# A change to a kernel

A Trainium2 kernel in Tile. Each change is traced through the code before it is run; then its result is given, and at the end why.

## The inputs

The reference program's inputs, by name, type and shape:

~~~text
x: float32 [64, 128, 28, 28]
L0_conv_w1: float32 [128, 128, 3, 3]
L0_conv_w2: float32 [128, 128, 3, 3]
L0_conv_mask2: float32 [128, 128, 3, 3]
L0_conv_gamma1: float32 [128]
L0_conv_beta1: float32 [128]
L0_conv_gamma2: float32 [128]
L0_conv_beta2: float32 [128]
L1_conv_Wq: float32 [16, 128]
L1_conv_bq: float32 [16]
L1_conv_Wk: float32 [16, 128]
L1_conv_bk: float32 [16]
L1_conv_Wv: float32 [128, 128]
L1_conv_bv: float32 [128]
L1_conv_gamma: float32 [1]
L2_conv_norm_w: float32 [128]
L2_conv_norm_b: float32 [128]
L2_conv_W_in: float32 [320, 128]
L2_conv_conv_w: float32 [160, 4]
L2_conv_conv_b: float32 [160]
L2_conv_W_x: float32 [56, 160]
L2_conv_W_dt: float32 [160, 8]
L2_conv_b_dt: float32 [160]
L2_conv_A_log: float32 [160, 24]
L2_conv_D: float32 [160]
L2_conv_W_out: float32 [128, 160]
L2_conv_fusion_w: float32 [128, 128]
L2_conv_scale: float32 [1]
L3_conv_in_proj_w: float32 [64, 16]
L3_conv_conv_w: float32 [32, 4]
L3_conv_conv_b: float32 [32]
L3_conv_x_proj_w: float32 [33, 32]
L3_conv_dt_proj_w: float32 [32, 1]
L3_conv_dt_proj_b: float32 [32]
L3_conv_A_log: float32 [32, 16]
L3_conv_D: float32 [32]
L3_conv_out_proj_w: float32 [16, 32]
L3_conv_gn_gamma: float32 [128]
L3_conv_gn_beta: float32 [128]
~~~

## The kernel

This version passes the check below. Parts that the changes do not touch are left out, as marked.

~~~python
from contextlib import ExitStack
import concourse.bass as bass
import concourse.tile as tile
from concourse import bass_isa, mybir
from concourse.masks import make_identity
from concourse._compat import with_exitstack
F32 = mybir.dt.float32
BF16 = mybir.dt.bfloat16
AF = mybir.ActivationFunctionType
ALU = mybir.AluOpType
AX = mybir.AxisListType
PSUM = bass.MemoryType.PSUM
DRAM = bass.MemoryType.DRAM
C = 128
HW = 28
T = HW * HW
HT = T // 2
MAGIC = 12582912.0
BN_EPS = 1e-5
VEC = dict(
    gamma1=1, beta1=1, gamma2=1, beta2=1,
    att_gamma=1, bq=1, bk=1,
# ... lines 23 to 31 left out
def columns(widths):
    at, out = 0, {}
    for name, w in widths.items():
        out[name] = (at, at + w)
        at += w
    return out, at
VEC_AT, NVEC = columns(VEC)
PK3_AT, NPK3 = columns(PK3)
PK4_AT, NPK4 = columns(PK4)
TOK_AT = columns(PK4 | PK4_TOK)[0]
def halves(ap):
    return ap.rearrange("p (h x) -> p h x", h=2)
@with_exitstack
def tile_kernel(ctx: ExitStack, tc: tile.TileContext, x, w1t, w2t, m2t, vecs, pk3, pk4, out):
    nc = tc.nc
    NB = x.shape[0]
    cpool = ctx.enter_context(tc.tile_pool(name="cpool", bufs=1))
    dram = ctx.enter_context(tc.tile_pool(name="dram", bufs=1, space=DRAM))
    vec = cpool.tile([C, NVEC], F32, name="vec")
    nc.sync.dma_start(vec, vecs)
    def v(name, i=0, p=C):
        a = VEC_AT[name][0] + i
        return vec[:p, a : a + 1]
    ident = cpool.tile([C, C], F32, name="ident")
    make_identity(nc, ident)
    eps = cpool.tile([C, 1], F32, name="eps")
    nc.vector.memset(eps, BN_EPS)
    x2d = [dram.tile([C, T], F32, name=f"x2d{b}") for b in range(NB)]
    utd = [dram.tile([C, 2, T], F32, name=f"utd{b}") for b in range(NB)]
    ztd = [dram.tile([C, 2, T], F32, name=f"ztd{b}") for b in range(NB)]
    c2d, s2, b2x15 = conv_block(tc, cpool, dram, x, w1t, w2t, m2t, v, eps)
    tables = Tables(tc)
# ... lines 64 to 66 left out
def bn_affine(nc, pool, stats, gamma, beta, unit, eps, name):
    mv = pool.tile([C, 2], F32, name=f"mv{name}")
    nc.vector.bn_aggr(mv, stats.rearrange("p n s -> p (n s)"))
    std = pool.tile([C, 1], F32, name=f"std{name}")
    nc.scalar.activation(std, mv[:, 1:2], AF.Sqrt, bias=eps, scale=unit * unit)
    rstd = pool.tile([C, 1], F32, name=f"rstd{name}")
    nc.vector.reciprocal(rstd, std)
    s = pool.tile([C, 1], F32, name=f"s{name}")
    nc.vector.tensor_scalar(s, rstd, gamma, unit, ALU.mult, ALU.mult)
    ms = pool.tile([C, 1], F32, name=f"ms{name}")
    nc.vector.tensor_mul(ms, mv[:, 0:1], s)
    b15 = pool.tile([C, 1], F32, name=f"b15{name}")
# ... lines 79 to 85 left out
        acc = ps[:, half, :HT].rearrange("p (h w) -> p h w", w=HW)
# ... lines 87 to 97 left out
def conv_block(tc, cpool, dram, x, w1t, w2t, m2t, v, eps):
    nc = tc.nc
    NB = x.shape[0]
    GRP = 2
    c1d = [dram.tile([C, GRP, T], F32, name=f"c1d{b}") for b in range(NB // GRP)]
    c2d = [dram.tile([C, T], F32, name=f"c2d{b}") for b in range(NB)]
    with ExitStack() as ctx:
        wp = ctx.enter_context(tc.tile_pool(name="wq", bufs=1))
        big = ctx.enter_context(tc.tile_pool(name="cv", bufs=3))
        ps = ctx.enter_context(tc.tile_pool(name="cvps", bufs=4, space=PSUM))
        def quantised(name, src, mask, dtype):
            w = wp.tile([C, 9 * C], F32, name="w", tag="wtmp", bufs=2)
            nc.sync.dma_start(w, src)
            if mask is not None:
                m = wp.tile([C, 9 * C], F32, name="m", tag="wtmp2")
                nc.sync.dma_start(m, mask)
                nc.vector.scalar_tensor_tensor(w, m, 0.5, w, ALU.is_gt, ALU.mult)
            t = wp.tile([C, 9 * C], F32, name="t", tag="wtmp3", bufs=2)
            nc.scalar.activation(t, w, AF.Tanh)
            mx = wp.tile([C, 1], F32, name=f"mx{name}")
            nc.vector.tensor_reduce(mx, t, AX.X, ALU.max, apply_absolute_value=True)
            mxa = wp.tile([C, 1], F32, name=f"mxa{name}")
            nc.gpsimd.partition_all_reduce(mxa, mx, C, bass_isa.ReduceOp.max)
            r = wp.tile([C, 1], F32, name=f"r{name}")
# ... lines 122 to 126 left out
            q = wp.tile([C, 9, C], dtype, name=f"q{name}")
# ... lines 128 to 131 left out
        st1 = wp.tile([C, NB * 2, 6], F32, name="st1")
        for g in range(NB // GRP):
            xt = big.tile([C, GRP, T], F32, name="xt")
            nc.sync.dma_start(xt, x[g * GRP : (g + 1) * GRP].rearrange("b c t -> c b t"))
            raw = big.tile([C, GRP, T], F32, name="raw")
            for k in range(GRP):
                acc = ps.tile([C, 2, 512], F32, name="acc")
# ... lines 139 to 144 left out
        s1x15 = wp.tile([C, 1], F32, name="s1x15")
        nc.vector.tensor_scalar(s1x15, s1, 15.0, None, ALU.mult)
        st2 = wp.tile([C, NB * 2, 6], F32, name="st2")
        for g in range(NB // GRP):
            ld = big.tile([C, GRP, T], F32, name="xt")
            nc.sync.dma_start(ld, c1d[g])
            act = big.tile([C, GRP, T], F32, name="act")
            nc.scalar.activation(act, ld, AF.Relu, bias=b1x15, scale=s1x15)
            nc.vector.tensor_scalar(act, act, 15.0, MAGIC, ALU.min, ALU.add)
            qa = big.tile([C, GRP, T], BF16, name="qa")
            nc.vector.tensor_scalar(qa, act, MAGIC, None, ALU.subtract)
            for k in range(GRP):
                acc = ps.tile([C, 2, 512], F32, name="acc")
                conv3x3(nc, acc, q2, qa[:, k, :])
                raw = big.tile([C, T], F32, name="raw2")
# ... lines 160 to 162 left out
                nc.sync.dma_start(c2d[g * GRP + k], raw)
        s2, b2x15 = bn_affine(nc, cpool, st2, v("gamma2"), v("beta2"), 1.0 / 225.0, eps, "2")
    return c2d, s2, b2x15
class Tables:
    def __init__(self, tc):
        self.tc, self.load, self.since = tc, None, []
    def behind(self, ins, others):
        for o in others:
            self.tc.add_manual_dep(
                ins.ins, o.ins.name,
                mybir.DependencyInfo(mybir.DependencyClass.NoSync, mybir.DependencyReason.DATA), reason="table",
            )
    def act(self, *args, **kw):
        ins = self.tc.nc.scalar.activation(*args, **kw)
        if args[2] in (AF.Exp, AF.Ln, AF.Silu):
            if self.load is not None:
                self.behind(ins, [self.load])
            self.since.append(ins)
    def use(self, name):
        ins = self.tc.nc.scalar.preload_act_table_set(name)
        self.behind(ins, self.since or ([] if self.load is None else [self.load]))
        self.load, self.since = ins, []
EXP_LN = "natural_log_exp_and_others"
SILU = "silu_and_others"
def attention_and_mamba(tc, tables, x, c2d, s2, b2x15, x2d, utd, ztd, pk3, pk4, vec, v, ident, eps):
    nc = tc.nc
    act = tables.act
    NB = x.shape[0]
    NT, TP = 7, 112
    NQ, NG = 5, 6
    QT, ET = T // 4, T // 8
    HW2 = HT + ET
    dram = tc.tile_pool(name="dram3", bufs=2, space=DRAM)
    with ExitStack() as ctx:
        dram = ctx.enter_context(dram)
        x1d = [dram.tile([C, T], F32, name=f"x1d{i}", bufs=1) for i in range(4)]
        wp = ctx.enter_context(tc.tile_pool(name="w3", bufs=1))
        pk = wp.tile([C, NPK3], F32, name="pk")
        nc.sync.dma_start(pk, pk3[:, :NPK3])
        def w(name, a=0, b=None, p=C):
            lo, hi = PK3_AT[name]
            return pk[:p, lo + a : (hi if b is None else lo + b)]
        mean_w = wp.tile([C, C], F32, name="mean_w")
        nc.vector.memset(mean_w, 1.0 / C)
        wxc = wp.tile([C, 256], F32, name="wxc")
        wz = wp.tile([C, 256], F32, name="wz")
        nc.sync.dma_start(wz, pk4[:, TOK_AT["Wz"][0] : TOK_AT["Wz"][1]])
        taps = wp.tile([C, 4, 160], F32, name="taps")
        winz = wp.tile([C, 160], F32, name="winz")
        bias = wp.tile([C, 2, 5], F32, name="bias")
        with tc.tile_pool(name="w3t", bufs=1) as tp, tc.tile_pool(name="w3p", bufs=1, space=PSUM) as pp:
            tmp2 = tp.tile([C, 256], F32, name="tmp2")
            nc.sync.dma_start(wxc, pk4[:, TOK_AT["P1"][0] : TOK_AT["P1"][1]])
            nc.sync.dma_start(tmp2, pk4[:, TOK_AT["P2"][0] : TOK_AT["P2"][1]])
            nc.vector.tensor_mul(wxc, wxc, tmp2)
            once = tp.tile([C, 960], F32, name="once")
            nc.sync.dma_start(once, pk3[:, NPK3:])
            cwr = once[:, :640].rearrange("p (k d) -> p k d", k=4)
            win = once[:, 640:]
            nc.vector.tensor_scalar(winz, win[:, 160:], v("norm_w"), None, ALU.mult)
            winx = tp.tile([C, 160], F32, name="winx")
            nc.vector.tensor_scalar(winx, win[:, :160], v("norm_w"), None, ALU.mult)
            nc.vector.tensor_tensor(taps, cwr, winx.unsqueeze(1).broadcast_to([C, 4, 160]), ALU.mult)
            inb_ps = pp.tile([C, 512], F32, name="inb_ps")
            inb = tp.tile([C, 4], F32, name="inb")
            for i, at in enumerate((0, 160)):
                nc.tensor.matmul(
                    inb_ps[:, i : i + 1], lhsT=win[:, at : at + C], rhs=v("norm_b"), start=True, stop=True
                )
                nc.vector.tensor_copy(inb[:, i : i + 1], inb_ps[:, i : i + 1])
            for i, at in enumerate((128, 288)):
                for j in range(4):
                    nc.tensor.matmul(
                        inb_ps[32 * j : 32 * j + 32, 2 + i : 3 + i], lhsT=win[:, at : at + 32], rhs=v("norm_b"),
                        start=True, stop=True,
                    )
                nc.vector.tensor_copy(inb[:, 2 + i : 3 + i], inb_ps[:, 2 + i : 3 + i])
            sums = tp.tile([C, 2, 4], F32, name="sums")
            for i, part in enumerate("AB"):
                nc.vector.tensor_copy(sums[:, i, 0:1], v(f"cw{part}", 0))
                for k in range(1, 4):
                    nc.vector.tensor_add(sums[:, i, k : k + 1], sums[:, i, k - 1 : k], v(f"cw{part}", k))
                nc.vector.tensor_scalar(sums[:, i], sums[:, i], inb[:, 2 * i : 2 * i + 1], None, ALU.mult)
                nc.vector.tensor_add(bias[:, i, 0:1], sums[:, i, 3:4], v(f"cb{part}"))
                nc.vector.tensor_copy(bias[:, i, 1:2], inb[:, 2 * i + 1 : 2 * i + 2])
                for t in range(3):
                    nc.vector.tensor_scalar(
                        bias[:, i, 2 + t : 3 + t], sums[:, i, 2 - t : 3 - t], -1.0, None, ALU.mult
                    )
        p2 = ctx.enter_context(tc.tile_pool(name="p3", bufs=2))
        p1 = ctx.enter_context(tc.tile_pool(name="p3b", bufs=1))
        st = ctx.enter_context(tc.tile_pool(name="st3", bufs=3))
        pss = ctx.enter_context(tc.tile_pool(name="pss3", bufs=1, space=PSUM))
        psb = ctx.enter_context(tc.tile_pool(name="psb3", bufs=2, space=PSUM))
        psh = ctx.enter_context(tc.tile_pool(name="psh3", bufs=1, space=PSUM))
        psy = ctx.enter_context(tc.tile_pool(name="psy3", bufs=1, space=PSUM))
        def wide_psum():
            return pss.tile([C, 2, 512], F32, name="wide")
        def bank():
            return psb.tile([C, 512], F32, name="bank")
        def product(dst, terms):
            for i, (lhsT, rhs) in enumerate(terms):
                nc.tensor.matmul(dst, lhsT=lhsT, rhs=rhs, start=(i == 0), stop=(i == len(terms) - 1))
        def quarters(dst, terms, first=True):
            for i, (lhsT, rhs) in enumerate(terms):
                for j in range(4):
                    nc.tensor.matmul(
                        dst[32 * j : 32 * j + 32], lhsT=lhsT, rhs=rhs[:, j * QT : (j + 1) * QT],
                        start=(first and i == 0), stop=(i == len(terms) - 1), skip_group_check=True,
                    )
        def product_q(dst, h, lhsT, lhsT4, ab):
            nc.tensor.matmul(dst, lhsT=lhsT, rhs=ab[:, h, :HT], start=True, stop=False)
            for k in range(2):
                nc.tensor.matmul(
                    dst[:, k * QT : (k + 1) * QT], lhsT=lhsT4(2 * h + k), rhs=ab[:, :, HT:], start=False, stop=(k == 1)
                )
        def eighths(m):
            return m.rearrange("p (h x) -> p h x", h=2)
        A = wp.tile([C, NG * NQ], F32, name="A")
        a0 = VEC_AT["Alog"][0]
        act(A, vec[:, a0 : a0 + NG * NQ], AF.Exp)
        nc.vector.tensor_scalar(A, A, -1.0, None, ALU.mult)
        fold = wp.tile([C, 32], F32, name="fold")
        for r in range(4):
            nc.vector.tensor_copy(fold[32 * r : 32 * r + 32, :], ident[32 * r : 32 * r + 32, 32 * r : 32 * r + 32])
        def tmp(name, n=T):
            return p2.tile([C, n], F32, name=name, tag="tmp", bufs=9)
        def both(name):
            return p2.tile([C, 2, HW2], F32, name=name, tag="both", bufs=3)
        HALF = [slice(h * HT, (h + 1) * HT) for h in range(2)]
        def attention(b):
            raw = tmp("raw")
            nc.sync.dma_start(raw, c2d[b])
            idn = tmp("idn")
            nc.sync.dma_start(idn, x[b])
            nc.vector.scalar_tensor_tensor(raw, raw, s2, idn, ALU.mult, ALU.add)
            act(raw, raw, AF.Relu, bias=b2x15, scale=15.0)
            nc.vector.tensor_scalar(raw, raw, 15.0, MAGIC, ALU.min, ALU.add)
            x0 = p1.tile([C, T], F32, name="x0")
            nc.vector.tensor_scalar(x0, raw, MAGIC, 1.0 / 15.0, ALU.subtract, ALU.mult)
            acc = wide_psum()
            for h in range(2):
                product(acc[:48, h, :HT], [(w("WqkT"), x0[:, HALF[h]])])
            qt = p1.tile([16, T], F32, name="qt")
            kt = p1.tile([16, T], F32, name="kt")
            act(halves(qt), acc[0:16, :, :HT], AF.Identity, bias=v("bq", p=16))
            k0 = VEC_AT["bk"][0]
            act(halves(kt), acc[32:48, :, :HT], AF.Identity, bias=vec[32:48, k0 : k0 + 1])
            yield
            vt_ps = wide_psum()[:TP]
            for j in range(NT):
                nc.tensor.matmul(
                    vt_ps[:, j // 4, (j % 4) * C : (j % 4 + 1) * C],
                    lhsT=x0[:, j * TP : (j + 1) * TP], rhs=w("WvT"), start=True, stop=True,
                )
            vt = p1.tile([TP, NT, C], F32, name="vt")
            for h, n in ((0, 4), (1, 3)):
                nc.vector.tensor_tensor(
                    vt[:, 4 * h : 4 * h + n, :],
                    vt_ps[:, h, : n * C].rearrange("p (j c) -> p j c", c=C),
                    w("bv", p=TP).unsqueeze(1).broadcast_to([TP, n, C]),
                    ALU.add,
                )
            yield
            x1 = p2.tile([C, T], F32, name="x1", bufs=3)
            rows = {}
            def transposed(i, h, n):
                e, rden, et = rows[i]
                tr = bank()[:TP]
                for j in range(n):
                    nc.tensor.matmul(
                        tr[:, j * TP : (j + 1) * TP], lhsT=e[:, (4 * h + j) * TP : (4 * h + j + 1) * TP],
                        rhs=ident[:TP, :TP], is_transpose=True,
                        start=(j == 0), stop=(j == n - 1), skip_group_check=True,
                    )
                act(et[:, 4 * h : 4 * h + n, :], tr[:, : n * TP].rearrange("p (j c) -> p j c", c=TP), AF.Copy)
            for i in range(NT + 1):
                if i < NT:
                    sc = wide_psum()[:TP]
                    for h in range(2):
                        product(sc[:, h, :HT], [(qt[:, i * TP : (i + 1) * TP], kt[:, HALF[h]])])
                    nmax = p2.tile([TP, 1], F32, name="nmax")
                    nc.vector.tensor_reduce(nmax, sc[:, :, :HT], AX.XY, ALU.max, negate=True)
                if i > 0:
                    transposed(i - 1, 0, 4)
                yield
                if i < NT:
                    e = p2.tile([TP, T], F32, name="e")
                    den = p2.tile([TP, 1], F32, name="den")
                    act(halves(e), sc[:, :, :HT], AF.Exp, bias=nmax, accum_out=den)
                    rden = p2.tile([TP, 1], F32, name="rden")
                    nc.vector.reciprocal(rden, den)
                    rows[i] = e, rden, p1.tile([TP, NT, TP], F32, name="et")
                if i > 0:
                    transposed(i - 1, 1, 3)
                yield
                if i > 0:
                    _, rden, et = rows.pop(i - 1)
                    av = bank()
                    for j in range(NT):
                        nc.tensor.matmul(
                            av[:TP, :C], lhsT=et[:, j, :], rhs=vt[:, j, :], start=(j == 0), stop=(j == NT - 1)
                        )
                    avn = p2.tile([TP, C], F32, name="avn")
                    act(avn, av[:TP, :C], AF.Copy, scale=rden)
                    nc.tensor.matmul(
                        av[:, C : C + TP], lhsT=avn, rhs=ident[:TP, :TP], is_transpose=True,
                        start=True, stop=True, skip_group_check=True,
                    )
                    cols = slice((i - 1) * TP, i * TP)
                    nc.vector.scalar_tensor_tensor(
                        x1[:, cols], av[:, C : C + TP], v("att_gamma"), x0[:, cols], ALU.mult, ALU.add
                    )
                    yield
            nc.sync.dma_start(x1d[b % 4], x1)
            return x1
        ready = []
        def silus(extra=()):
            tables.use(SILU)
            for m in extra:
                act(m, m, AF.Silu)
            for tok, dst in ready:
                act(tok, tok, AF.Silu)
                nc.sync.dma_start(dst, tok)
            ready.clear()
            tables.use(EXP_LN)
        def inputs(x1):
            s = tmp("s")
            swapped = x1.rearrange("p (h w) -> p w h", w=HW)
            s_wh = s.rearrange("p (w h) -> p w h", h=HW)
            act(s[0:32], x1[0:32], AF.Copy)
            act(s[32:64], x1[32:64, ::-1], AF.Copy)
            act(s_wh[64:96], swapped[64:96], AF.Copy)
            act(s_wh[96:128], swapped[96:128, ::-1, ::-1], AF.Copy)
            for h in range(2):
                acc = bank()[:, :HT]
                product(acc, [(mean_w, s[:, HALF[h]])])
                nc.vector.tensor_sub(s[:, HALF[h]], s[:, HALF[h]], acc)
            yield
            sq = tmp("sq")
            act(sq, s, AF.Square)
            for h in range(2):
                acc = bank()[:, :HT]
                product(acc, [(mean_w, sq[:, HALF[h]])])
                act(sq[:, HALF[h]], acc, AF.Ln, bias=eps)
            act(sq, sq, AF.Exp, scale=-0.5)
            yield
            xn = tmp("xn", T + 3)
            nc.gpsimd.memset(xn[:, 0:3], 0.0)
            nc.gpsimd.tensor_tensor(xn[:, 3:], s, sq, ALU.mult)
            yield
            shifted = [xn[:, k : k + T] for k in range(4)]
            u = p2.tile([C, 2, HW2], F32, name="u")
            z = p2.tile([C, 2, HW2], F32, name="z")
            acc = bank()
            quarters(acc[:, :QT], [(taps[:, k, C:], shifted[k]) for k in range(4)])
            quarters(acc[:, QT : 2 * QT], [(winz[:, C:], shifted[3])], first=False)
            act(u[:, :, HT:], eighths(acc[:, :QT]), AF.Identity, bias=bias[:, 1, 0:1])
            act(z[:, :, HT:], eighths(acc[:, QT : 2 * QT]), AF.Identity, bias=bias[:, 1, 1:2])
            nc.gpsimd.tensor_tensor(u[:32, 0, HT : HT + 3], u[:32, 0, HT : HT + 3], bias[:32, 1, 2:5], ALU.add)
            yield
            for h in range(2):
                acc = bank()[:, :HT]
                product(acc, [(taps[:, k, :C], shifted[k][:, HALF[h]]) for k in range(4)])
                act(u[:, h, :HT], acc, AF.Identity, bias=bias[:, 0, 0:1])
                yield
            nc.gpsimd.tensor_tensor(u[:, 0, 0:3], u[:, 0, 0:3], bias[:, 0, 2:5], ALU.add)
            for h in range(2):
                acc = bank()[:, :HT]
                product(acc, [(winz[:, :C], shifted[3][:, HALF[h]])])
                act(z[:, h, :HT], acc, AF.Identity, bias=bias[:, 0, 1:2])
            yield
            silus((u, z))
            yield
            dbc = p1.tile([56, T], F32, name="dbc")
            for h in range(2):
                acc = bank()[:56, :HT]
                product_q(acc, h, w("WxA"), lambda j: w("WxB", j * 56, (j + 1) * 56), u)
                act(dbc[:, HALF[h]], acc, AF.Copy)
            bcd = dram.tile([48, T], F32, name="bcd")
            nc.sync.dma_start(bcd, dbc[8:56])
            dt = dbc[:8]
            yield
            ab, pos = both("ab"), both("pos")
            for h in range(2):
                acc = bank()[:, :HT]
                product(acc, [(w("WdtT", 0, C, 8), dt[:, HALF[h]])])
                act(ab[:, h, :HT], acc, AF.Abs, bias=v("bdtA"))
                act(pos[:, h, :HT], acc, AF.Relu, bias=v("bdtA"))
            acc = bank()[:, :QT]
            quarters(acc, [(w("WdtT", C, 160, 8), dt)])
            act(ab[:, :, HT:], eighths(acc), AF.Abs, bias=v("bdtB"))
            act(pos[:, :, HT:], eighths(acc), AF.Relu, bias=v("bdtB"))
            yield
            act(ab, ab, AF.Exp, scale=-1.0)
            w1 = both("w1")
# ... lines 459 to 465 left out
            dud = dram.tile([2, 160, T], F32, name="dud")
            for m, src in enumerate((pos, ab)):
                nc.sync.dma_start(halves(dud[m, :C]), src[:, :, :HT])
                for j in range(4):
# ... lines 470 to 473 left out
        def rows_bc(b, g):
            bcd = given[b][2]
            for k, name in enumerate("BC"):
                t = p2.tile([C, T], F32, name=f"{name}r", bufs=2)
                n = 24 * k + 4 * g
                nc.sync.dma_start(t, bcd[n : n + 4, :].unsqueeze(1).broadcast_to([4, 32, T]))
                rows_of[name, b, g] = t
        def rows_d(b, q, k):
            name = ("dr", "ur")[k]
            t = p2.tile([C, T], F32, name=name, bufs=NQ)
            nc.sync.dma_start(t, given[b][3][k, 32 * q : 32 * q + 32, :].unsqueeze(0).broadcast_to([4, 32, T]))
            rows_of[name, b, q] = t
        def after(b, ys):
            z = given.pop(b)[1]
            x1 = tmp("x1r")
            nc.sync.dma_start(x1, x1d[b % 4])
            nc.gpsimd.tensor_tensor(ys, ys, z, ALU.mult)
            r = p1.tile([C, T], F32, name="r")
            r_hw = r.rearrange("p (h w) -> p w h", w=HW)
            back = r[:, ::-1]
            back_hw = r_hw[:, ::-1, ::-1]
            for h in range(2):
                acc = bank()[:, :HT]
                product_q(acc, h, w("WoutA"), lambda j: w("WoutB", j * C, (j + 1) * C), ys)
                half = acc.rearrange("p (w h) -> p w h", h=HW)
                act(r[0:32, HALF[h]], acc[0:32], AF.Copy)
                act(back[32:64, HALF[h]], acc[32:64], AF.Copy)
                act(r_hw[64:96, h * 14 : (h + 1) * 14], half[64:96], AF.Copy)
                act(back_hw[96:128, h * 14 : (h + 1) * 14], half[96:128], AF.Copy)
                yield
            x2 = p1.tile([C, T], F32, name="x2")
            for h in range(2):
                acc = bank()[:, :HT]
                product(acc, [(w("fwT"), r[:, HALF[h]])])
                nc.vector.scalar_tensor_tensor(x2[:, HALF[h]], acc, v("scale"), x1[:, HALF[h]], ALU.mult, ALU.add)
            nc.sync.dma_start(x2d[b], x2)
            yield
            for dst, weight, bt in ((utd, wxc, "cbT"), (ztd, wz, None)):
                for dh in range(2):
                    tok = tmp("tok")
                    for h in range(2):
                        acc = bank()[:, :HT]
                        product(acc, [(weight[:, dh * C : (dh + 1) * C], x2[:, HALF[h]])])
                        act(tok[:, HALF[h]], acc, AF.Identity, **(dict(bias=v(bt, dh)) if bt else {}))
                    ready.append((tok, dst[b][:, dh, :]))
                yield
        x1s, given, rows_of, decays, hs, cs, yps = {}, {}, {}, {}, {}, {}, {}
        idle = iter(())
        def at(n):
            b, n = divmod(n, NG * NQ)
            return (b,) + divmod(n, NQ)
        def on_gpsimd(g, q):
            return q == 1 or (q == 3 and g % 2 == 1)
        def in_psum(g, q):
            return q == 2 or (q == 4 and on_gpsimd(g, 3))
        def attend(b):
            x1s[b] = yield from attention(b)
        def prepare(b):
            given[b] = yield from inputs(x1s.pop(b))
        def inject(n):
            b, g, q = at(n)
            if n == 0:
                rows_bc(0, 0)
                for i in range(NQ):
                    for k in range(2):
                        rows_d(0, i, k)
            h = hs[n] = st.tile([C, T], F32, name="h", bufs=10)
            nc.gpsimd.tensor_tensor(h, rows_of["ur", b, q], rows_of["B", b, g], ALU.mult)
            if q == 0:
                nxt = (b, g + 1) if g + 1 < NG else (b + 1, 0)
                if nxt[0] < NB:
                    rows_bc(*nxt)
            if g == NG - 1 and b + 1 < NB:
                rows_d(b + 1, q, 1)
        def decay(n):
            b, g, q = at(n)
            if in_psum(g, q):
                a = psh.tile([C, 1024], F32, name="ah")[:, :T]
            else:
                a = st.tile([C, T], F32, name="a", bufs=4)
            k = g * NQ + q
            act(a, rows_of["dr", b, q], AF.Exp, scale=A[:, k : k + 1])
            decays[n] = a
            if g == NG - 1 and b + 1 < NB:
                rows_d(b + 1, q, 0)
        def scan(n):
            b, g, q = at(n)
            a, h = decays.pop(n), hs[n]
            if in_psum(g, q):
                state = a
            elif on_gpsimd(g, q):
                state = h
            else:
                state = psh.tile([C, 1024], F32, name="ah")[:, :T]
            nc.vector.tensor_tensor_scan(state, a, h, 0.0, ALU.mult, ALU.add)
            (nc.gpsimd if on_gpsimd(g, q) else nc.vector).tensor_tensor(h, state, rows_of["C", b, g], ALU.mult)
        def sums(n):
            b, g, q = at(n)
            if q == 3:
                if g == 0:
                    yps[b] = psy.tile([C, 2, 512], F32, name="y")
                for hf in range(2):
                    for i in range(4):
                        nc.tensor.matmul(
                            yps[b][32 * i : 32 * i + 32, hf, :HT], lhsT=fold, rhs=hs[n - 3 + i][:, HALF[hf]],
                            start=(g == 0), stop=False, skip_group_check=True,
                        )
                for i in range(4):
                    del hs[n - 3 + i]
            elif q == 4:
                h = hs.pop(n)
                for hf in range(2):
                    for j in range(4):
                        lo = j * QT + hf * ET
                        nc.tensor.matmul(
                            yps[b][32 * j : 32 * j + 32, hf, HT:HW2], lhsT=fold, rhs=h[:, lo : lo + ET],
                            start=False, stop=(g == NG - 1), skip_group_check=True,
                        )
        def result(b):
            u, y = given[b][0], yps.pop(b)
            yo = p1.tile([C, 2, HW2], F32, name="yo")
            nc.vector.scalar_tensor_tensor(yo[:, :, :HT], u[:, :, :HT], v("DA"), y[:, :, :HT], ALU.mult, ALU.add)
            nc.vector.scalar_tensor_tensor(yo[:, :, HT:], u[:, :, HT:], v("DB"), y[:, :, HT:HW2], ALU.mult, ALU.add)
            return yo
        for b in range(2):
            for _ in attend(b):
                pass
        for _ in prepare(0):
            pass
        AHEAD, NU = 5, NG * NQ
        total = NB * NU
        sides = [idle] * 3
        for n in range(-AHEAD, total):
            if n >= 0 and n % NU == 0:
                b = n // NU
                sides = [
                    after(b - 1, result(b - 1)) if b > 0 else idle,
                    prepare(b + 1) if b + 1 < NB else idle,
                    attend(b + 2) if b + 2 < NB else idle,
                ]
            if n + AHEAD < total:
                inject(n + AHEAD)
            if 0 <= n + 3 < total and not in_psum(*at(n + 3)[1:]):
                decay(n + 3)
            if n >= 0:
                scan(n)
            if 0 <= n + 2 < total and in_psum(*at(n + 2)[1:]):
                decay(n + 2)
            if n >= 0:
                sums(n)
                for steps in sides:
                    next(steps, None)
                if n % NU == NU - 1:
                    for steps in sides:
                        for _ in steps:
                            pass
        for _ in after(NB - 1, result(NB - 1)):
            pass
        silus()
def token_mamba(tc, tables, x2d, utd, ztd, pk4, v, ident, eps, out, NB):
    nc = tc.nc
    NPIX = NB * T
    G = 14
    NGRP = NPIX // (G * C)
    PX = G * C
    NS, ND, NK, DB = 16, 16, 8, 4
    NBLK = ND // DB
    F = DB * NS * G
    DG = DB * G
    chunks = [(g, min(4, G - g)) for g in range(0, G, 4)]
    dram = tc.tile_pool(name="dram4", bufs=1, space=DRAM)
    with ExitStack() as ctx:
        dram = ctx.enter_context(dram)
        wp = ctx.enter_context(tc.tile_pool(name="w4", bufs=1))
        A = wp.tile([C, 512], F32, name="A")
        pk = wp.tile([C, NPK4], F32, name="pk")
        nc.sync.dma_start(pk, pk4[:, :NPK4])
        ap = ctx.enter_context(tc.tile_pool(name="a4", bufs=2))
        p2 = ctx.enter_context(tc.tile_pool(name="p4", bufs=2))
        p1 = ctx.enter_context(tc.tile_pool(name="p4b", bufs=1))
        db = ctx.enter_context(tc.tile_pool(name="db4", bufs=5))
        cp = ctx.enter_context(tc.tile_pool(name="c4", bufs=4))
        xrp = ctx.enter_context(tc.tile_pool(name="xr4", bufs=4))
        ps = ctx.enter_context(tc.tile_pool(name="ps4", bufs=3, space=PSUM))
        psd = ctx.enter_context(tc.tile_pool(name="psd4", bufs=1, space=PSUM))
        psh = ctx.enter_context(tc.tile_pool(name="psh4", bufs=1, space=PSUM))
        psy = ctx.enter_context(tc.tile_pool(name="psy4", bufs=2, space=PSUM))
        def w(name, a=0, b=None):
            lo, hi = PK4_AT[name]
            return pk[:, lo + a : (hi if b is None else lo + b)]
        grp = wp.tile([C, C], F32, name="grp")
# ... lines 665 to 667 left out
        ygd = [dram.tile([C, PX], F32, name=f"ygd{i}") for i in range(2)]
# ... lines 669 to 671 left out
        def bank():
            return ps.tile([C, 512], F32, name="bank")
        xr = {}
        def finish_image(b):
            xo = xr.pop(b)
            stats = p2.tile([C, 2, 6], F32, name="stats")
            for h in range(2):
                nc.vector.bn_stats(stats[:, h, :], xo[:, h * HT : (h + 1) * HT])
            mv = p2.tile([C, 2], F32, name="mv")
# ... lines 681 to 683 left out
            sm = p2.tile([C, 8], F32, name="sm", bufs=4)
# ... lines 685 to 696 left out
            res = p1.tile([C, T], F32, name="res")
            nc.sync.dma_start(res, x2d[b])
            e = p1.tile([C, T], F32, name="gate")
# ... lines 700 to 707 left out
        def load_rows(src, k, dh, g, n):
            lo, hi = k * PX + g * C, k * PX + (g + n) * C
            t = cp.tile([C, 512], F32, name="rows", bufs=6)
            for b in range(lo // T, (hi - 1) // T + 1):
                p, q = max(lo, b * T), min(hi, (b + 1) * T)
                nc.sync.dma_start(t[:, p - lo : q - lo], src[b][:, dh, p - b * T : q - b * T])
            return t
        group = {}
        def x_proj(k):
            BC = p2.tile([C, NK, 2 * NS, G], F32, name="BC")
            BCf = BC.rearrange("p t j g -> p (t j) g")
            acc = psd.tile([C, 512], F32, name="dt")
# ... lines 720 to 741 left out
            small = p2.tile([C, 2, NK, G], F32, name="small")
            nc.vector.tensor_copy(small[:, 0].rearrange("p t g -> p (t g)"), acc[:, : NK * G])
            prod = p1.tile([C, NK, NS, G], F32, name="w1")
# ... lines 745 to 754 left out
        def of_tg(m):
            return m.unsqueeze(2).broadcast_to([C, NK, ND, G])
        def delta_u(k, dh):
            small = group[k][1]
            delta = p2.tile([C, NK, ND, G], F32, name="delta")
# ... lines 760 to 762 left out
            u = p2.tile([C, NK, ND, G], F32, name="u")
# ... lines 764 to 777 left out
            e = p1.tile([C, NK, ND, G], F32, name="e")
# ... lines 779 to 781 left out
            w1 = p1.tile([C, NK, ND, G], F32, name="w1")
# ... lines 783 to 791 left out
            diag = p1.tile([C, NK, ND, G], F32, name="diag")
            nc.vector.tensor_tensor(diag, u, of_tg(small[:, 1]), ALU.mult)
            half[k, dh] = delta, u, diag
        def exps(k, dh, i):
            delta = half[k, dh][0]
            a = ap.tile([C, NK - 1, DB, NS, G], F32, name="a")
            for d in range(DB):
                for n in range(NS):
                    col = (dh * ND + i * DB + d) * NS + n
                    act(a[:, :, d, n, :], delta[:, 1:, i * DB + d, :], AF.Exp, scale=A[:, col : col + 1])
            return a
        def block(k, dh, i, a, ysb):
            BC = group[k][0]
# ... lines 805 to 808 left out
            def B(t):
                return BC[:, t, :NS, :].rearrange("p n g -> p (n g)").unsqueeze(1).broadcast_to([C, DB, NS * G])
            def Cc(t):
                return BC[:, t, NS:, :].rearrange("p n g -> p (n g)").unsqueeze(1).broadcast_to([C, DB, NS * G])
            def of_dg(m):
                return m.unsqueeze(2).broadcast_to([C, DB, NS, G])
            def inject(t):
                x = db.tile([C, DB, NS, G], F32, name="db")
                nc.gpsimd.tensor_tensor(
                    x, of_dg(du[:, t, ds, :]), BC[:, t, :NS, :].unsqueeze(1).broadcast_to([C, DB, NS, G]), ALU.mult
                )
                return x
            at = lambda t: a[:, t - 1]
            h = psh.tile([C, 1024], F32, name="h")[:, :F]
            h_d = h.rearrange("p (d x) -> p d x", d=DB)
            late = p1.tile([C, 2, DB, NS, G], F32, name="late")
# ... lines 825 to 834 left out
            y = psy.tile([C, 512], F32, name="y")[:, : NK * DG]
# ... lines 836 to 842 left out
        def gate(k, dh, ysb):
            yf = ysb.rearrange("p t d g -> p (t d) g")
            for g, n in chunks:
# ... lines 846 to 853 left out
                yg = cp.tile([C, 512], F32, name="yg", bufs=3)
# ... lines 855 to 858 left out
                else:
                    yg0 = cp.tile([C, 512], F32, name="yg", bufs=3)
# ... lines 861 to 868 left out
                    while at < lo + m:
                        b, o = divmod(at, T)
                        c = min(lo + m - at, T - o)
                        if b not in xr:
                            xr[b] = xrp.tile([C, T], F32, name="xr")
# ... lines 874 to 876 left out
            if dh == 1:
                for b in sorted(xr):
                    if (b + 1) * T <= (k + 1) * PX:
                        yield from finish_image(b)
                        yield
        def take(steps, n):
            for _ in range(n):
                next(steps, None)
        halves_ = [(k, dh) for k in range(NGRP) for dh in range(2)]
        for _ in x_proj(0):
            pass
        for _ in delta_u(0, 0):
            pass
        a = exps(0, 0, 0)
        ends = iter(())
        for q, (k, dh) in enumerate(halves_):
            following = halves_[q + 1] if q + 1 < len(halves_) else None
            ysb = p1.tile([C, NK, ND, G], F32, name="ysb")
# ... lines 895 to 912 left out
        for _ in ends:
            pass
def pack(np, widths, parts):
    cols = []
    for name, width in widths.items():
        a = np.asarray(parts[name])
        a = a.reshape(a.shape[0], -1)
        assert a.shape[1] == width, name
        if a.shape[0] < C:
            a = np.concatenate([a, np.zeros((C - a.shape[0], width), np.float32)], 0)
        cols.append(a)
    return np.ascontiguousarray(np.concatenate(cols, 1))
def host_layout(np, i):
# ... lines 926 to 929 left out
    tail = lambda a: np.tile(a[C:], (4,) + (1,) * (a.ndim - 1))
# ... lines 931 to 933 left out
    vecs = dict(
        gamma1=f("L0_conv_gamma1"), beta1=f("L0_conv_beta1"), gamma2=f("L0_conv_gamma2"), beta2=f("L0_conv_beta2"),
        att_gamma=np.tile(f("L1_conv_gamma"), C), bq=f("L1_conv_bq"), bk=np.concatenate([np.zeros(32, np.float32), f("L1_conv_bk")]),
# ... lines 937 to 939 left out
        scale=np.tile(L2("scale"), C),
        Alog=alog.reshape(5, 32, 6, 4).transpose(3, 1, 2, 0).reshape(C, 30),
        cbT=np.tile(L3("conv_b").reshape(2, 16), 8).T, DT=np.tile(L3("D").reshape(2, 16), 8).T,
        gn_gamma=L3("gn_gamma"), gn_beta=L3("gn_beta"),
    )
    def by_quarter(a):
        out = np.zeros((4, 32, 4, a.shape[1]), np.float32)
        for j in range(4):
            out[j, :, j] = a
        return out.reshape(C, -1)
    W_x, W_out = L2("W_x").T, L2("W_out").T
    p3 = dict(
        WqkT=np.concatenate([f("L1_conv_Wq").T, np.zeros((C, 16), np.float32), f("L1_conv_Wk").T], 1), WvT=f("L1_conv_Wv").T, bv=full(f("L1_conv_bv")),
        WxA=W_x[:C], WxB=by_quarter(W_x[C:]), WdtT=L2("W_dt").T,
        WoutA=W_out[:C], WoutB=by_quarter(W_out[C:]), fwT=L2("fusion_w").T,
    )
# ... lines 956 to 984 left out
def kernel(**inputs):
# ... lines 986 to 990 left out
    given, args = {}, []
    for name, a in arrays.items():
        given[f"in_{name}"] = a
        args.append(nc.dram_tensor(f"in_{name}", a.shape, mybir.dt.from_np(a.dtype), kind="ExternalInput").ap())
    NB = arrays["x"].shape[0]
    out = nc.dram_tensor("out", (NB, C, T), F32, kind="ExternalOutput").ap()
# ... lines 997 to 1001 left out
~~~

## The check

Each version is built for the chip and then run in the instruction-level simulator with its race detector on. The run must end, and the outputs must be finite and agree with the reference within bounds. A version can fail by a data race, a semaphore race, a deadlock, NaN or inf, wrong values, a read of memory that it has not written, or a refusal by the build. The simulator fills memory that was never written with NaN and refuses most reads of bytes that still belong to an earlier tile. Tile gives a tile its slot at its first write; tiles of one tag take their slots in the order in which the code first writes them, while other ready work may be reordered; a deadlock over slots is found when the kernel is built.

## Change 1, to the kernel above

~~~diff
--- before.py
+++ after.py
@@ -178,9 +178,10 @@
             if self.load is not None:
                 self.behind(ins, [self.load])
             self.since.append(ins)
-    def use(self, name):
+        return ins
+    def use(self, name, after=()):
         ins = self.tc.nc.scalar.preload_act_table_set(name)
-        self.behind(ins, self.since or ([] if self.load is None else [self.load]))
+        self.behind(ins, (self.since or ([] if self.load is None else [self.load])) + list(after))
         self.load, self.since = ins, []
 EXP_LN = "natural_log_exp_and_others"
 SILU = "silu_and_others"
@@ -210,6 +211,8 @@
         taps = wp.tile([C, 4, 160], F32, name="taps")
         winz = wp.tile([C, 160], F32, name="winz")
         bias = wp.tile([C, 2, 5], F32, name="bias")
+        fixA = wp.tile([3, C], F32, name="fixA")
+        fixB = wp.tile([3, 32], F32, name="fixB")
         with tc.tile_pool(name="w3t", bufs=1) as tp, tc.tile_pool(name="w3p", bufs=1, space=PSUM) as pp:
             tmp2 = tp.tile([C, 256], F32, name="tmp2")
             nc.sync.dma_start(wxc, pk4[:, TOK_AT["P1"][0] : TOK_AT["P1"][1]])
@@ -249,6 +252,12 @@
                     nc.vector.tensor_scalar(
                         bias[:, i, 2 + t : 3 + t], sums[:, i, 2 - t : 3 - t], -1.0, None, ALU.mult
                     )
+            for i, (fix, n) in enumerate(((fixA, C), (fixB, 32))):
+                rows_ps = pp.tile([C, 512], F32, name=f"rows_ps{i}")
+                nc.tensor.matmul(
+                    rows_ps[:3, :n], lhsT=bias[:n, i, 2:5], rhs=ident[:n, :n], start=True, stop=True
+                )
+                nc.vector.tensor_copy(fix, rows_ps[:3, :n])
         p2 = ctx.enter_context(tc.tile_pool(name="p3", bufs=2))
         p1 = ctx.enter_context(tc.tile_pool(name="p3b", bufs=1))
         st = ctx.enter_context(tc.tile_pool(name="st3", bufs=3))
@@ -285,8 +294,15 @@
         fold = wp.tile([C, 32], F32, name="fold")
         for r in range(4):
             nc.vector.tensor_copy(fold[32 * r : 32 * r + 32, :], ident[32 * r : 32 * r + 32, 32 * r : 32 * r + 32])
-        def tmp(name, n=T):
-            return p2.tile([C, n], F32, name=name, tag="tmp", bufs=9)
+        DA = wp.tile([C, C], F32, name="DA")
+        DB = wp.tile([C, C], F32, name="DB")
+        nc.vector.tensor_scalar(DA, ident, v("DA"), None, ALU.mult)
+        nc.vector.tensor_scalar(DB, ident, v("DB"), None, ALU.mult)
+        xn = wp.tile([C, T + 3], F32, name="xn")
+        nc.vector.memset(xn[:, 0:3], 0.0)
+        shifted = [xn[:, k : k + T] for k in range(4)]
+        def tmp(name):
+            return p2.tile([C, T], F32, name=name, tag="tmp", bufs=8)
         def both(name):
             return p2.tile([C, 2, HW2], F32, name=name, tag="both", bufs=3)
         HALF = [slice(h * HT, (h + 1) * HT) for h in range(2)]
@@ -324,7 +340,7 @@
                     ALU.add,
                 )
             yield
-            x1 = p2.tile([C, T], F32, name="x1", bufs=3)
+            x1 = p2.tile([C, T], F32, name="x1")
             rows = {}
             def transposed(i, h, n):
                 e, rden, et = rows[i]
@@ -377,8 +393,8 @@
             nc.sync.dma_start(x1d[b % 4], x1)
             return x1
         ready = []
-        def silus(extra=()):
-            tables.use(SILU)
+        def silus(extra=(), after=()):
+            tables.use(SILU, after)
             for m in extra:
                 act(m, m, AF.Silu)
             for tok, dst in ready:
@@ -404,35 +420,38 @@
             for h in range(2):
                 acc = bank()[:, :HT]
                 product(acc, [(mean_w, sq[:, HALF[h]])])
-                act(sq[:, HALF[h]], acc, AF.Ln, bias=eps)
+                act(sq[:, HALF[h]], acc, AF.Identity, bias=eps)
+            act(sq, sq, AF.Ln)
             act(sq, sq, AF.Exp, scale=-0.5)
             yield
-            xn = tmp("xn", T + 3)
-            nc.gpsimd.memset(xn[:, 0:3], 0.0)
             nc.gpsimd.tensor_tensor(xn[:, 3:], s, sq, ALU.mult)
             yield
-            shifted = [xn[:, k : k + T] for k in range(4)]
             u = p2.tile([C, 2, HW2], F32, name="u")
-            z = p2.tile([C, 2, HW2], F32, name="z")
+            z = p2.tile([C, 2, HW2], F32, name="z", bufs=3)
             acc = bank()
             quarters(acc[:, :QT], [(taps[:, k, C:], shifted[k]) for k in range(4)])
+            nc.tensor.matmul(
+                acc[:32, 0:3], lhsT=fixB, rhs=ident[:3, :3], start=False, stop=True, skip_group_check=True
+            )
             quarters(acc[:, QT : 2 * QT], [(winz[:, C:], shifted[3])], first=False)
             act(u[:, :, HT:], eighths(acc[:, :QT]), AF.Identity, bias=bias[:, 1, 0:1])
             act(z[:, :, HT:], eighths(acc[:, QT : 2 * QT]), AF.Identity, bias=bias[:, 1, 1:2])
-            nc.gpsimd.tensor_tensor(u[:32, 0, HT : HT + 3], u[:32, 0, HT : HT + 3], bias[:32, 1, 2:5], ALU.add)
             yield
             for h in range(2):
                 acc = bank()[:, :HT]
                 product(acc, [(taps[:, k, :C], shifted[k][:, HALF[h]]) for k in range(4)])
+                if h == 0:
+                    nc.tensor.matmul(
+                        acc[:, 0:3], lhsT=fixA, rhs=ident[:3, :3], start=False, stop=True, skip_group_check=True
+                    )
                 act(u[:, h, :HT], acc, AF.Identity, bias=bias[:, 0, 0:1])
                 yield
-            nc.gpsimd.tensor_tensor(u[:, 0, 0:3], u[:, 0, 0:3], bias[:, 0, 2:5], ALU.add)
             for h in range(2):
                 acc = bank()[:, :HT]
                 product(acc, [(winz[:, :C], shifted[3][:, HALF[h]])])
-                act(z[:, h, :HT], acc, AF.Identity, bias=bias[:, 0, 1:2])
-            yield
-            silus((u, z))
+                last = act(z[:, h, :HT], acc, AF.Identity, bias=bias[:, 0, 1:2])
+            yield
+            silus((u, z), [last])
             yield
             dbc = p1.tile([56, T], F32, name="dbc")
             for h in range(2):
@@ -487,14 +506,15 @@
             z = given.pop(b)[1]
             x1 = tmp("x1r")
             nc.sync.dma_start(x1, x1d[b % 4])
-            nc.gpsimd.tensor_tensor(ys, ys, z, ALU.mult)
+            yo = p1.tile([C, 2, HW2], F32, name="yo")
+            nc.vector.tensor_tensor(yo, ys[:, :, :HW2], z, ALU.mult)
             r = p1.tile([C, T], F32, name="r")
             r_hw = r.rearrange("p (h w) -> p w h", w=HW)
             back = r[:, ::-1]
             back_hw = r_hw[:, ::-1, ::-1]
             for h in range(2):
                 acc = bank()[:, :HT]
-                product_q(acc, h, w("WoutA"), lambda j: w("WoutB", j * C, (j + 1) * C), ys)
+                product_q(acc, h, w("WoutA"), lambda j: w("WoutB", j * C, (j + 1) * C), yo)
                 half = acc.rearrange("p (w h) -> p w h", h=HW)
                 act(r[0:32, HALF[h]], acc[0:32], AF.Copy)
                 act(back[32:64, HALF[h]], acc[32:64], AF.Copy)
@@ -518,7 +538,6 @@
                     ready.append((tok, dst[b][:, dh, :]))
                 yield
         x1s, given, rows_of, decays, hs, cs, yps = {}, {}, {}, {}, {}, {}, {}
-        idle = iter(())
         def at(n):
             b, n = divmod(n, NG * NQ)
             return (b,) + divmod(n, NQ)
@@ -529,6 +548,8 @@
         def attend(b):
             x1s[b] = yield from attention(b)
         def prepare(b):
+            while b not in x1s:
+                yield
             given[b] = yield from inputs(x1s.pop(b))
         def inject(n):
             b, g, q = at(n)
@@ -550,7 +571,7 @@
             if in_psum(g, q):
                 a = psh.tile([C, 1024], F32, name="ah")[:, :T]
             else:
-                a = st.tile([C, T], F32, name="a", bufs=4)
+                a = st.tile([C, T], F32, name="a", bufs=5)
             k = g * NQ + q
             act(a, rows_of["dr", b, q], AF.Exp, scale=A[:, k : k + 1])
             decays[n] = a
@@ -572,11 +593,18 @@
             if q == 3:
                 if g == 0:
                     yps[b] = psy.tile([C, 2, 512], F32, name="y")
+                    u = given[b][0]
+                    for hf in range(2):
+                        for D, cols in ((DA, slice(0, HT)), (DB, slice(HT, HW2))):
+                            nc.tensor.matmul(
+                                yps[b][:, hf, cols], lhsT=D, rhs=u[:, hf, cols], start=(D is DA), stop=False,
+                                skip_group_check=True,
+                            )
                 for hf in range(2):
                     for i in range(4):
                         nc.tensor.matmul(
                             yps[b][32 * i : 32 * i + 32, hf, :HT], lhsT=fold, rhs=hs[n - 3 + i][:, HALF[hf]],
-                            start=(g == 0), stop=False, skip_group_check=True,
+                            start=False, stop=False, skip_group_check=True,
                         )
                 for i in range(4):
                     del hs[n - 3 + i]
@@ -589,12 +617,6 @@
                             yps[b][32 * j : 32 * j + 32, hf, HT:HW2], lhsT=fold, rhs=h[:, lo : lo + ET],
                             start=False, stop=(g == NG - 1), skip_group_check=True,
                         )
-        def result(b):
-            u, y = given[b][0], yps.pop(b)
-            yo = p1.tile([C, 2, HW2], F32, name="yo")
-            nc.vector.scalar_tensor_tensor(yo[:, :, :HT], u[:, :, :HT], v("DA"), y[:, :, :HT], ALU.mult, ALU.add)
-            nc.vector.scalar_tensor_tensor(yo[:, :, HT:], u[:, :, HT:], v("DB"), y[:, :, HT:HW2], ALU.mult, ALU.add)
-            return yo
         for b in range(2):
             for _ in attend(b):
                 pass
@@ -602,15 +624,16 @@
             pass
         AHEAD, NU = 5, NG * NQ
         total = NB * NU
-        sides = [idle] * 3
+        begin = {}
+        for b in range(NB):
+            begin.setdefault((b + 1) * NU, []).append(lambda b=b: after(b, yps.pop(b)))
+            if b >= 1:
+                begin.setdefault(max(0, (b - 2) * NU + NU // 2), []).append(lambda b=b: prepare(b))
+            if b >= 2:
+                begin.setdefault(max(0, (b - 2) * NU - NU // 2), []).append(lambda b=b: attend(b))
+        sides = []
         for n in range(-AHEAD, total):
-            if n >= 0 and n % NU == 0:
-                b = n // NU
-                sides = [
-                    after(b - 1, result(b - 1)) if b > 0 else idle,
-                    prepare(b + 1) if b + 1 < NB else idle,
-                    attend(b + 2) if b + 2 < NB else idle,
-                ]
+            sides += [steps() for steps in begin.get(n, ())]
             if n + AHEAD < total:
                 inject(n + AHEAD)
             if 0 <= n + 3 < total and not in_psum(*at(n + 3)[1:]):
@@ -621,14 +644,10 @@
                 decay(n + 2)
             if n >= 0:
                 sums(n)
-                for steps in sides:
-                    next(steps, None)
-                if n % NU == NU - 1:
-                    for steps in sides:
-                        for _ in steps:
-                            pass
-        for _ in after(NB - 1, result(NB - 1)):
-            pass
+                sides = [steps for steps in sides if next(steps, True) is None]
+        for steps in sides + [steps() for steps in begin[total]]:
+            for _ in steps:
+                pass
         silus()
 def token_mamba(tc, tables, x2d, utd, ztd, pk4, v, ident, eps, out, NB):
     nc = tc.nc
~~~

### Trace

1. Hunks in order.
- `Tables.act` returns its instruction. `use` takes `after` and adds those edges to the table load.
- Setup: new tiles `fixA` [3,128] and `fixB` [3,32], filled through `rows_ps0` and `rows_ps1` in pool `w3p`.
- `DA`, `DB` and a persistent `xn` enter `wp`; `shifted` is built once. Tag `tmp` goes from 9 to 8 slots and `x1` from 3 to 2.
- `silus` passes `after` on.
- `inputs`: Ln moves to a whole-tile pass, `z` gets 3 slots, and the two gpsimd corrections of `u` become matmuls into `acc`.
- `after`: `yo` is formed from PSUM `ys` and `z` on VectorE.
- `prepare` polls `x1s`; tag `a` goes from 4 to 5 slots.
- `sums`: D·u enters bank `y` by matmul; `result` is removed.
- Driver: a `begin` schedule replaces the per-image `sides` and their draining at the image end.

2. `fixA`/`fixB`. `lhsT=bias[:n, i, 2:5]` is [n,3] and `rhs=ident[:n,:n]` is [n,n], so the output is [3,n], copied in full into `fix`. `bias[:, i, 2:5]` is written by the loop just above, and `ident` long before. The bank count of `w3p` is 1+2 = 3. Later `lhsT=fixA, rhs=ident[:3,:3]` gives [128,3] at `acc[:, 0:3]`, and `fixB` gives [32,3] at `acc[:32, 0:3]`. The second lies in the rows and columns of quarter 0, and both feed the elements of `u` that the removed gpsimd adds corrected. Both additions precede the Identity read. This closes in shape and place.

3. Do those matmuls accumulate? The PSUM page of the Trainium skill says a matmul without `first_mm` adds where the bit is set. `product` and `quarters` have set columns 0..2 in the quadrants written, so the correction adds. The `winz` quarters then write columns 196..391 with `first=False`, on bits cleared by the first group, and overwrite. Correct.

4. D·u in bank `y`. At g=0, q=3 the order per `hf` is DA with `start=True` on columns 0..391, which clears the bank over four quadrants. DB follows on 392..489 with start False and overwrites. The folds come after with `start=False`, and the q=4 folds add onto DB's columns. `DA` is `ident` times a per-partition scalar, hence diagonal. `u` already holds its Silu, as in the removed `result`. The values agree.

5. `nc.vector.tensor_tensor(yo, ys[:, :, :HW2], z, ...)` has one PSUM input and one SBUF input, both [128,2,490], which VectorE may take. Pool `psy` has one slot. `after(b)` starts at n=(b+1)·30 and emits this read on that trip; the next `y` is first written at n+3. The tag order is good.

6. `xn`: columns 0..2 come from the memset. The rest is written per image by gpsimd; readers and the next writer are ordered by tile tracking, being one tile. No unwritten read.

7. SBUF space in bytes. Pool `p3`: `tmp` 25088, `both` 11760, `x1` 6272, `e` 6272, `avn` 1024, `u` 7840, `z` 11760, `Br`/`Cr` 12544, `dr`/`ur` 31360; about 113,920. Pool `p3b`: about 29,456. Pool `st3`: 31360+15680 = 47,040. `w3`: about 16,900. The sum is about 207,300, plus `cpool` under about 1,100, against about 212,800. Lines 459-465 and part of `VEC` are left out, so this is the printed part only; it shows no overflow. PSUM: wide 2, bank 2, ah 2, y 2 = 8 banks.

8. Does `tmp` with 8 slots hold at the tail? The image count divides into groups of 1792 pixels only at multiples of 16 (784·16/1792 = 7), and the 64 of the input list is one. The last `prepare(63)` begins at 1845 and calls `silus` near 1852. `after(61)`, `after(62)` and `after(63)` then leave 12 `tok` tiles for the final `silus()`, against 8 slots. `x1r` of image 63 needs a slot whose release is a Silu emitted later. That Silu waits on the table load, which waits on `since`: decays and earlier table functions, none depending on `after(63)`. It can therefore be moved ahead, and no cycle is shown here.

9. The new schedule of attentions. `attend(b)` begins at `max(0, (b - 2) * NU - NU // 2)` with NU=30: b=2 at max(0,-15)=0, b=3 at 15, b=4 at 45. The spacing is 30 from b=3 on, but only 15 between b=2 and b=3. How many trips does `attention` need? Two yields up front, two for i=0, and three for each of i=1..7: 25 yields, finished on the 26th `next`. So `attend(2)` ends at n=25 and runs together with `attend(3)` from n=15. From b=3 on, 26 trips fit in 30.

10. The earlier driver had one `attend` per image and drained all `sides` when `n % NU == NU - 1`, so attentions never overlapped. That draining is gone. `prepare` got a poll, `while b not in x1s`, but `attend` has no such guard.

11. Can the tiles carry two attentions? `x0`, `qt`, `kt`, `vt` and `et` come from `p1`, bufs=1; `wide` comes from `pss`, bufs=1. At n=15 `attend(2)` makes its 16th `next`, the third step of i=4. It still has i=5..7 ahead, each reading `x0[:, cols]` in the write to `x1`.
On the same trip, later in `sides`, `attend(3)` emits its write of `x0` and `acc = wide_psum()`, written by a matmul with `rhs=x0[:, HALF[h]]`.
At n=16 `attend(2)` emits `sc = wide_psum()` for i=5.

12. Could reordering free it? `x0`(3) gets the slot only when every accessor of `x0`(2) is done, including the i=7 read at n=24. That read needs `av`, hence `et`, `e` and the `sc` tiles of i=5 and i=6. Tiles of tag `wide` are first written in code order, so `sc`(2, i=5) comes after `acc`(3). `acc`(3) needs `x0`(3), which needs `x0`(2) released, which needs `sc`(2, i=5). The cycle is closed, and moving other ready work forward cannot break it, because the `wide` order is fixed. `qt`/`kt` add a second such cycle: `qt`(2) is read by `sc` at i=6 and has one slot. This needs image 3 to exist, which four `x1d` buffers and the pixel grouping both imply.

13. Correcting a possible doubt on step 9: `sides` advances each generator once per n and starts it on the trip of its `begin` key, so `attend(2)` has had exactly 15 `next` calls before n=15. It cannot have finished.

14. Weighing. The D·u fold, corrections, gating and space close on printed lines; the tail of `tmp` closes through reordering. The overlap of `attend(2)` and `attend(3)` over the single slots of `x0` and `wide` is a cycle on every schedule and arises while the build allocates slots, before any values exist. The forecast is a deadlock found at the build.

Verdict before the run: it deadlocks (chance of passing: 4 in 100).

### Result

The version deadlocked.

~~~text
DeadlockException: Deadlock detected!
Tile x0_5021 (needed by I-5022, InstTensorScalarPtr from kernel.py::318) is waiting for a slot of tag 'x0' (without tag= or offset=, a tile's tag is its name) of pool 'p3b' (bufs=1); all of that tag's slots are held by x0_4575.
Tile Cr_5708 (needed by I-5709, InstDMACopy from kernel.py::498) is waiting for a slot of tag 'Cr' (without tag= or offset=, a tile's tag is its name) of pool 'p3' (bufs=2); all of that tag's slots are held by Cr_5321, Cr_5490.
Tile h_5820 (needed by I-5821, InstTensorTensor from kernel.py::562) is waiting for a slot of tag 'h' (without tag= or offset=, a tile's tag is its name) of pool 'st3' (bufs=10); all of that tag's slots are held by h_5486, h_5530, h_5561, h_5590, h_5649, h_5704, h_5733, h_5763, h_5777, h_5796.
Tile Br_5876 (needed by I-5877, InstDMACopy from kernel.py::498) is waiting for a slot of tag 'Br' (without tag= or offset=, a tile's tag is its name) of pool 'p3' (bufs=2); all of that tag's slots are held by Br_5706, Br_5822.
If the tiles on a line above must be live at the same time, raise bufs= for their tag or give some of them another tag.
  line 1016, in kernel: with tile.TileContext(nc, schedule_with_timeline_sim=True) as tc:
~~~

## Trying a fix

Steps 9 to 12 found this: x0_5021, image 3's, waits for single-slot 'x0' of 'p3b', held by image 2's x0_4575. The Cr, h and Br waits are likely consequences. attend must wait for its predecessor; x1s cannot signal that, since prepare pops it.

~~~diff
--- before.py
+++ after.py
@@ -546,6 +546,10 @@
         def in_psum(g, q):
             return q == 2 or (q == 4 and on_gpsimd(g, 3))
+        attended = []
         def attend(b):
+            while len(attended) < b:
+                yield
             x1s[b] = yield from attention(b)
+            attended.append(b)
         def prepare(b):
             while b not in x1s:
~~~

attend(3) now starts at n=25, after the last step of attend(2); images 4 and 5 start at 50 and 75, and image 6 keeps its 105. No two attentions interleave on x0, qt, kt or wide. given[3] is needed at n=80, and prepare(3) can start at 50. No tile is added. The tail still holds 12 tok tiles against 8 slots and rests on reordering; left-out lines keep some doubt. Passing is likelier than not. Chance of passing: 75 in 100.

The patched version passed the check.

The pass confirms that ordering the attentions removes the deadlock, and that the tail of `tmp` and the rest of the change hold in the simulator; the patched version was not run on a chip. The guard cures the fault. It gives up the overlap of attentions: image 3 moves from trip 15 to 25 and image 4 from 45 to 50, and `prepare(3)` moves from 45 to 50 with them. The patch leaves the slots of `Cr`, `h` and `Br` as they were, so their waits needed no repair of their own.

## Why change 1 failed

The rule is that a tile gets a slot only when every use of the tile that holds it is done. Two live instances of one generator can share a slot if the earlier tile's remaining uses do not wait on the later tile's first write; reordering may then move them ahead even where the code writes them later, as in step 8. If they do wait on it, the build deadlocks. Here the order of first writes within `wide` closes the cycle, and the message does not print that link. Before the change, one `attend` per image and the drain at `n % NU == NU - 1` protected these lines.

On a chip. The build stops while the instructions are being ordered, so no program exists and nothing reaches a chip.

The trace in hindsight. Steps 9 to 12 decided it, and their counts hold. The message confirms `x0` and does not print `wide`. The second cycle of step 12, through `qt`/`kt` and `wide`, stands in the code but is not in the message; the patched version has neither, as its attentions run one after another. Step 7 leaned on left-out lines (459-465, part of `VEC`), and step 8 on reordering. The failing message named neither space nor tag `tmp`, and the pass of the patched version bears both out for the check.

To carry over. When a driver of generators drops a drain or changes start steps, count each generator's yields against the gap to the next start of the same generator. If two instances can overlap, check for every tag they share whether the uses that must free a slot wait on the write that needs it, be it through data, through the order of first writes or through another edge, such as those to the table load.
